# A change to a kernel

A Trainium2 kernel in raw Bass. Each change is traced through the code before it is run; then its result is given, and at the end why.

## The inputs

From the reference program:

~~~python
kernel_name = 'mk_gps_d1_gnn_r8_a39a78'
~~~

The reference program's inputs, by name, type and shape:

~~~text
x: float32 [6250, 256]
src: int32 [100000]
dst: int32 [100000]
L0_gnn_W: float32 [256, 256]
L0_gnn_conv_bias: float32 [256]
L0_gnn_ln_weight: float32 [256]
L0_gnn_ln_bias: float32 [256]
L0_gnn_prelu_a: float32 [1]
L0_mix_t: float32 [4]
L0_mix_w_qkv: float32 [256, 384]
L0_mix_mem_kv: float32 [2, 4, 32, 4]
L0_mix_w_out: float32 [128, 256]
L0_mix_b_out: float32 [256]
L0_mix_g_out: float32 [256]
L0_mix_g_pre: float32 [256]
L0_ffn_gamma: float32 [256]
L0_ffn_beta: float32 [256]
L0_ffn_Wr: float32 [256, 8]
L0_ffn_br: float32 [8]
L0_ffn_W1: float32 [8, 256, 512]
L0_ffn_b1: float32 [8, 512]
L0_ffn_W2: float32 [8, 512, 256]
L0_ffn_b2: float32 [8, 256]
~~~

## The kernel

This version passes the check below. Parts that the changes do not touch are left out, as marked.

~~~python
import concourse.bass as bass
from concourse import mybir
from contextlib import ExitStack
f32, i32, bf16, f16 = mybir.dt.float32, mybir.dt.int32, mybir.dt.bfloat16, mybir.dt.float16
i16 = mybir.dt.int16
ALU, ACT, AX = mybir.AluOpType, mybir.ActivationFunctionType, mybir.AxisListType
P = 128
N, E, D = 6250, 100000, 256
NX, HID, EPS = 8, 512, 1e-5
HEADS, DH, MEM = 4, 32, 4
KC = D // P
HC = HID // P
T = -(-N // P)
TAIL = N - (T - 1) * P
NP = T * P
GC = 4
GE = GC * P
NG = -(-E // GE)
GH = NG // 2
WIN = 96
NC = NG * GC
OHC = 14
# ... lines 23 to 27 left out
DBLK = ((0, 27), (27, 38), (38, 46), (46, 53), (53, 59), (59, 65), (65, 70), (70, 75))
ND = DBLK[-1][1]
NDB = len(DBLK)
DWB = (5, 5, 6, 7, 8, 8, 8, 9)
DW = max(DWB)
DLIM = P - DW
# ... lines 34 to 36 left out
assert all((d - 1) * -(-WIN // d) < WIN for d in DWB) and list(DWB) == sorted(DWB) and T * DW <= 512
GQ = NG - ND
FIRST = (1 - GQ) % 4
ZR = 6
WC = 2
NWC = -(-T // WC)
ACCW = N + P
assert ACCW >= (N // WIN + 1) * WIN and ND < GH and NG == 2 * GH and NG == 4 * T and NC % (2 * OHC) == 0 and T % 4 == 1
PADNODE = 8191
SW = -(-N // WIN)
NTILE = (2 * N + NX * (P - 1)) // P
# ... lines 48 to 63 left out
KS = 4
NKS = -(-T // KS)
def build(nc, a_x, a_src, a_dst, a_gw, a_cb, a_lnw, a_lnb, a_pre, a_wqkv, a_mk, a_mv, a_wout, a_bout,
# ... lines 67 to 72 left out
    with ExitStack() as ctx:
# ... lines 74 to 81 left out
        R1 = sb("R1", [P, T * D])
        R2 = sb("R2", [P, KC * NP])
        R3 = sb("R3", [P, KC * ACCW])
        RG = sb("RG", [P, 4 * W1ROW])
        x_all = R1[:, 0:T * D].rearrange("p (t f) -> p t f", f=D)
# ... lines 87 to 89 left out
        adj = [R1[:, b * T * P:(b + 1) * T * P].rearrange("p (j n) -> p j n", n=P) for b in range(2)]
# ... lines 91 to 98 left out
        grows = RG[:, 0:16 * D].rearrange("p (s f) -> p s f", f=D)
        dstrel = sb("dstrel", [P, NG + 1, GC])
        dslow = R1[:, T * P:T * P + NC].rearrange("p (g c) -> p g c", c=GC)
        dall = R1[:, 0:N]
# ... lines 103 to 132 left out
        cbf, lnwf, lnbf = (RG[:, 16 * D + KC * k:16 * D + KC * (k + 1)] for k in range(3))
# ... lines 134 to 137 left out
        dinv = sb("dinv", [P, T])
        rstd = sb("rstd", [P, T])
        zs_s = sb("zs_s", [P, T])
        zs_b = sb("zs_b", [P, T])
        cq = sb("cq", [P, T])
        x1s = sb("x1s", [P, T])
        x1b = sb("x1b", [P, T])
        ssq = sb("ssq", [P, T])
        sa = sb("sa", [P, T])
        sc = sb("sc", [P, T])
        sd = sb("sd", [P, T])
        slot = sb("slot", [P, 4, D])
        slotb = sb("slotb", [P, 2, D])
        kesl = sb("kesl", [P, 4, P])
        ksl, esl = kesl[:, 0:2, :], kesl[:, 2:4, :]
        qsl = esl
        qtl = vsl[:, :, 0:P]
        small = sb("small", [P, 64])
        S_t = sb("S_t", [P, 2, GC, WIN])
# ... lines 157 to 163 stand in the diff
            def done(self, ins):
                self.n = self.n + 1
                ins.then_inc(self.s, 1)
                self.eng.wait_ge(self.s, self.n)
        zflat = zrow[:, :, :].rearrange("p s f -> p (s f)")
        sflat = slot[:, :, :].rearrange("p s f -> p (s f)")
        dst_ld = zflat[:, 0:1024].bitcast(i32).rearrange("p (h e) -> p h e", h=2)
        dstf = zflat[:, 0:1024].rearrange("p (h e) -> p h e", h=2)
        src_ld = R3[:, 0:1024].bitcast(i32).rearrange("p (h e) -> p h e", h=2)
        srcf = R3[:, 0:1024].rearrange("p (h e) -> p h e", h=2)
        ends = R3[:, 1024:1024 + NC].bitcast(i32)
        hiI = R3[:, 2000:2000 + NC].bitcast(i32)
        loI = R3[:, 3000:3000 + NC].bitcast(i32)
        hiB = R3[:, 4000:4000 + NC // 2].bitcast(bf16)
        loB = R3[:, 4500:4500 + NC // 2].bitcast(bf16)
        relf = R3[:, 11600:12624].rearrange("p (h e) -> p h e", h=2)
        tmpf = sflat[:, 0:1024].rearrange("p (h e) -> p h e", h=2)
        dT = RG[:, 2048:2048 + NC].rearrange("p (g c) -> p g c", c=GC)
        slowT = RG[:, 2848:2848 + NC].rearrange("p (g c) -> p g c", c=GC)
# ... lines 183 to 200 left out
        ZG = ZD + ZA
        NZG = -(-(T - 1) // ZG)
# ... lines 203 to 215 left out
        with nc.Block(no_gpsimd_drain=True) as block:
# ... lines 217 to 226 left out
            dv = semaphore(phase, "p_dve_order")
# ... lines 228 to 255 left out
            tw = semaphore(phase, "p_table_written")
# ... lines 257 to 259 left out
            def _(sp):
# ... lines 261 to 264 left out
                for src_, dst_, sem_ in ((a_dst, dst_ld, d_in), (a_src, src_ld, e_in)):
                    for h, at in enumerate((0, E - FULL)):
                        sp.dma_start(dst_[0:GH, h, :], src_[at:at + FULL].rearrange("(p e) -> p e", e=GE)).then_inc(sem_, 16)
# ... lines 268 to 287 left out
                for g in range(NZG):
# ... lines 289 to 291 left out
                    sp.dma_start(table[lo * P:hi * P, :].rearrange("(t p) f -> p t f", p=P),
                                 x_all[:, lo:hi, :]).then_inc(tw, 16)
                sp.wait_ge(zd_ok, made(dve_tiles, T - 1))
                sp.wait_ge(za_ok, made(act_tiles, T - 1))
                sp.dma_start(table[(T - 1) * P:N, :], x_all[0:TAIL, T - 1, :]).then_inc(tw, 16)
# ... lines 297 to 299 left out
                sp.wait_ge(tw, 16 * (NZG + 1))
                sp.wait_ge(w_in, 16 * 12)
            @block.scalar
            def _(act):
# ... lines 304 to 313 left out
                def turned_out(dest, bank, h):
                    return act.activation(dest[:, h * GH:(h + 1) * GH, :].rearrange("p g c -> p c g"),
                                          ps[bank][:, 0:GC * GH].rearrange("p (c g) -> p c g", c=GC), ACT.Copy)
                for n, dest in enumerate((srci, dT)):
                    for h in range(2):
                        act.wait_ge(tr_ok, 2 * n + h + 1)
                        turned_out(dest, 2 * n + h, h).then_inc(tr_ev, 1)
# ... lines 321 to 346 left out
                for g in range(NZG):
# ... lines 348 to 367 left out
            def _(pool):
# ... lines 369 to 390 left out
                for _, g1, d in reversed(RUNS):
                    step(nc.gpsimd.affine_select(out=isd[:, 1:2], in_=isd[:, 1:2], compare_op=ALU.is_ge,
                                                 fill=float(-(-WIN // d)), base=-g1, pattern=[[0, 1]], channel_multiplier=1))
# ... lines 394 to 417 left out
                pool.wait_ge(tw, 16 * (NZG + 1))
                for q in range(EARLY):
                    for c in range(GC):
                        s = 4 * ((q + FIRST) % 4) + c
                        nc.gpsimd.indirect_dma_start(
                            out=grows[:, s, :], out_offset=None, in_=table,
# ... lines 424 to 490 left out
            def _(v):
# ... lines 492 to 495 left out
                ch = Chain(v, dv)
# ... lines 497 to 548 left out
                for g in range(NZG):
# ... lines 550 to 573 left out
                ch.done(nc.vector.tensor_tensor(tmpf[h, :, :], tmpf[h, :, :], relf[h, :, :], ALU.mult))
                ch.done(nc.vector.tensor_reduce(cols[h, 2:4], tmpf[h, :, :], AX.X, ALU.max))
                ch.done(nc.vector.tensor_tensor(cols[h, 2:3], cols[h, 2:3], isd[h, 1:2], ALU.mult))
                v.sem_inc(col_ok, 1)
                v.wait_ge(rel_ev, 2)
                v.wait_ge(tr_ev, 4)
                for g0, g1, d in RUNS:
                    nc.vector.tensor_scalar(slowT[:, g0:g1, :], dstrel[:, g0:g1, :], float(d), -1e6, ALU.is_lt, ALU.mult)
                ch.done(nc.vector.tensor_scalar(slowT[:, ND:NG, :], dstrel[:, ND:NG, :], float(WIN), -1e6, ALU.is_lt,
                                                ALU.mult))
                ch.done(nc.vector.tensor_tensor(slowT, slowT, dT, ALU.add))
                v.sem_inc(slow_ok, 1)
                v.wait_ge(bt_ok, 1)
                ch.done(nc.vector.tensor_copy(base_i[0:1, :], ps[6][0:1, 0:NG]))
                ch.done(nc.vector.tensor_scalar(off_i[0:1, :, :].rearrange("p c g -> p (c g)"), ps[7][0:1, 0:GC * GH], 0.0,
                                                float(DLIM), ALU.max, ALU.min))
                ch.done(nc.vector.tensor_copy(first_i[0:1, :], ps[7][0:1, GC * GH:(GC + 1) * GH]))
                ch.done(nc.vector.tensor_reduce(small[0:1, 0:1], ps[6][0:1, NG:2 * NG], AX.X, ALU.max))
                ch.done(nc.vector.tensor_scalar(flag_i[0:1, :], small[0:1, 0:1], float(WIN), None, ALU.is_ge))
                for p in range(BY_DVE):
# ... lines 594 to 599 stand in the diff
        negM = [small[:, 1:2], small[:, 2:3]]
        fade = [small[:, 3:4], small[:, 28:29]]
        ctx_s = slotb[:, 0, 0:P + 1]
        ks4 = kesl[:, :, :].rearrange("p s f -> p (s f)")
        cq_row = [zrow[:, 2 * k:2 * k + 2, :].rearrange("p s f -> p (s f)") for k in range(2)]
        et4 = zrow[:, 4:6, :].rearrange("p s f -> p (s f)")
        v4 = sflat[:, 0:KS * (P + 1)].rearrange("p (j e) -> p j e", j=KS)
        emk = small[:, 4:4 + MEM]
        emT = sb("emT", [MEM, P])
        mvT = sb("mvT", [MEM, P + 1])
        cn = slotb[:, 0, P:2 * P]
        cnT = slotb[:, 1, 0:P]
        key = dstrel[:, 0:ND, :].rearrange("p g c -> p (g c)")
        zero16 = slotb[:, 1, P:2 * P].bitcast(bf16)
        spare = sflat[:, KS * (P + 1):4 * D]
        hotk = [ohk[:, 0, :], ohk[:, 1, :], spare[:, 0:222].bitcast(bf16)[:, 0:T * DW],
                spare[:, 222:444].bitcast(bf16)[:, 0:T * DW]]
        hots = [ohs[:, 0, :], ohs[:, 1, :], ohs[:, 2, :], spare[:, 444:444 + P // 2].bitcast(bf16)]
# ... lines 618 to 629 stand in the diff
        BUILT = (0, 33, 47, 61, 74, 86, 95, 104, 112)
        USED = (33, 47, 61, 74, 86, 95, 104, 112, GQ - 2)
        def share(q, lo, hi, n):
            if not lo <= q < hi:
                return range(0)
            return range(n * (q - lo) // (hi - lo), n * (q - lo + 1) // (hi - lo))
        def quarter(seq, r):
            seq = list(seq)
            return seq[(len(seq) * r + 2) // 4:(len(seq) * (r + 1) + 2) // 4]
        def chunks(q):
            for (g0, g1), lo, hi in zip(DBLK, BUILT, BUILT[1:]):
                for m in share(q, lo, hi, (g1 - g0) * GC):
                    yield g0 * GC + m
        def products(q):
            for b in range(NDB):
                for j in share(q, USED[b], USED[b + 1], T):
# ... lines 646 to 652 stand in the diff
            return min(KS * k * P + KS * P, N) - KS * k * P
        def block_rows(b):
            return adj[b % 2][:, T - KC:T, :]
        def block_of(m):
            return next(b for b, (g0, g1) in enumerate(DBLK) if m < g1 * GC)
        phase = later
        with nc.Block(no_gpsimd_drain=True) as block:
            pe_done = semaphore(phase, "a_group_multiplied")
            s_ok = semaphore(phase, "a_onehots")
            acc_ok = semaphore(phase, "a_group_added")
            key_ok = semaphore(phase, "a_chunk_onehots")
            cnt_ps = semaphore(phase, "a_chunk_counted")
            cnt_ok = semaphore(phase, "a_chunk_added")
            clear = semaphore(phase, "a_counts_cleared")
            z_in = [semaphore(phase, f"a_z_rows{k}") for k in range(ZR)]
            z_used = semaphore(phase, "a_z_rows_used")
            blk_cp = semaphore(phase, "a_block_rows_copied")
            blk_t = semaphore(phase, "a_block_turned")
            blk_ok = semaphore(phase, "a_block_added")
# ... lines 672 to 678 left out
            v_ps = semaphore(phase, "a_values_psum")
# ... lines 680 to 706 left out
            root_in = semaphore(phase, "a_root_in")
            root_ok = semaphore(phase, "a_root_done")
            dv = semaphore(phase, "a_dve_order")
            gw_in = semaphore(phase, "a_late_weights_in")
            dr_ok = semaphore(phase, "a_dinv_rows_copied")
            dr_out = semaphore(phase, "a_dinv_rows_stored")
            da_in = semaphore(phase, "a_dinv_spread")
            @block.sync
            def _(sp):
                def z_rows(b, j):
                    i = b * T + j
                    if i >= ZR:
                        sp.wait_ge(z_used, i - ZR + 1)
                    n = P if j < T - 1 else TAIL
                    sp.dma_start(zrow[0:n, i % ZR, :], table[j * P:j * P + n, :]).then_inc(z_in[i % ZR], 16)
                def x_tile(t):
                    if t >= XR:
                        sp.wait_ge(res_ok, t - XR + 1)
                    if t < T - 1:
# ... lines 726 to 731 stand in the diff
                for k in range(NKS):
                    if k >= 2:
                        sp.wait_ge(k_ok, k - 1)
                    lo, n = KS * k * P, key_nodes(k)
                    sp.dma_start(cq_row[k % 2][:, 0:n],
                                 cflat[lo:lo + n].unsqueeze(0).to_broadcast([P, n])).then_inc(cr_in[k % 2], 16)
                sp.wait_ge(cx_ok, NKS + 1)
                for q in range(-2, GQ - 2):
                    for b, j in products(q + 2):
                        z_rows(b, j)
                    for t in share(q + 2, D0, D1, T):
                        x_tile(t)
                    if q == B1 + 6:
                        sp.wait_ge(dr_ok, 1)
                        sp.dma_start(dflat.rearrange("(t p) -> t p", p=P), ksl[0:T, 0, :]).then_inc(dr_out, 16)
# ... lines 747 to 757 stand in the diff
            def _(pool):
                for q in range(EARLY, GQ):
                    if q >= 4:
                        pool.wait_ge(pe_done, q - 3)
                    for c in range(GC):
                        s = 4 * ((q + FIRST) % 4) + c
                        nc.gpsimd.indirect_dma_start(
                            out=grows[:, s, :], out_offset=None, in_=table,
                            in_offset=bass.IndirectOffsetOnAxis(ap=srci[:, ND + q, c:c + 1], axis=0),
                        ).then_inc(got[s], 16)
            @block.tensor
            def _(pe):
                def aggregate(q, h):
                    if h == 0:
                        pe.wait_ge(s_ok, q + 1)
                        if q >= 2:
                            pe.wait_ge(acc_ok, q - 1)
                    for c in range(GC):
                        s = 4 * ((q + FIRST) % 4) + c
                        if h == 0:
                            pe.wait_ge(got[s], (q // 4) * 16 + 16)
                        last = nc.tensor.matmul(window(q % 2)[:, h, :], grows[:, s, h * P:(h + 1) * P],
                                                S_t[:, q % 2, c, :], start=c == 0, stop=c == GC - 1)
                    if h == KC - 1:
# ... lines 782 to 791 stand in the diff
                    pe.wait_ge(z_in[i % ZR], i // ZR * 16 + 16)
                    if j == 0:
                        pe.wait_ge(cnt_ok, DBLK[b][1] * GC)
                        if b > 0:
                            pe.wait_ge(blk_ok, b)
                    n = P if j < T - 1 else TAIL
                    nc.tensor.matmul(psD[:, 0:D], adj[b % 2][0:n, j, :], zrow[0:n, i % ZR, :], start=j == 0,
                                     stop=j == T - 1).then_inc(z_used, 1)
                def turn_block(b):
                    pe.wait_ge(blk_cp, b + 1)
                    for k in range(KC):
                        last = nc.tensor.transpose(psD[:, D + k * P:D + (k + 1) * P], block_rows(b)[:, k, :], ident[:, :])
                    last.then_inc(blk_t, 1)
                def keys(k):
                    if k >= 1:
                        pe.wait_ge(et_ok, k)
                    lo, n = KS * k * P, key_nodes(k)
                    for half in range(KC):
                        last = nc.tensor.matmul(psKT[:, 0:n], wqkv[:, half, P:2 * P], zT[:, half, lo:lo + n],
                                                start=half == 0, stop=half == KC - 1)
                    last.then_inc(k_ps, 1)
                def values(t):
                    if t >= KS:
                        pe.wait_ge(v_ok, t - KS + 1)
                    j = t % KS
# ... lines 817 to 819 left out
                    last.then_inc(v_ps, 1)
                def turn_exp(k):
                    pe.wait_ge(ex_ok, k + 1)
                    pe.wait_ge(k_top, k + 1)
                    for j, t in enumerate(key_tiles(k)):
# ... lines 825 to 827 left out
                def context(k):
                    pe.wait_ge(et_ok, k + 1)
                    pe.wait_ge(v_ok, key_tiles(k)[-1] + 1)
                    pe.wait_ge(cx_ok, k + 1)
                    tiles = key_tiles(k)
# ... lines 833 to 847 left out
                        pe.wait_ge(qt_ok, t)
                    nc.tensor.transpose(psT, ksl[:, t % 2, :], ident[:, :]).then_inc(qt_ps, 1)
                def attend(t):
                    pe.wait_ge(qt_ok, t + 1)
                    if t >= 1:
                        pe.wait_ge(o_ok, t)
                    nc.tensor.matmul(psO, qtl[:, t % 2, :], cw[:, :], start=True, stop=True).then_inc(o_ps, 1)
                def attention(q, r):
                    if q == 0 and r == 0:
                        nc.tensor.transpose(psT[0:T, :], cq[:, :], ident[:, :])
                        pe.wait_ge(mem_ok, 1)
                        nc.tensor.transpose(psKT[0:MEM, 0:P], emk, ident[:, :])
                        nc.tensor.transpose(psKT[0:MEM, P:2 * P], mvv[:, :], ident[:, :]).then_inc(pre_pe, 1)
                    if q == 0 and r == 3:
                        pe.wait_ge(pre_dve, 1)
                        nc.tensor.matmul(psC[:, 0:P + 1], emT[:, :], mvT[:, :], start=True, stop=True).then_inc(cx_ps, 1)
                    for k, at in key_turn(q, r):
                        if at == 0:
                            if k == 0:
                                pe.wait_ge(cr_ok, 1)
# ... lines 868 to 876 stand in the diff
                        nc.tensor.transpose(psT, cn, ident[:, :]).then_inc(mid_pe, 1)
                    if q == C1 + 2 and r == 2:
                        pe.wait_ge(mid_dve, 2)
                        nc.tensor.matmul(psO, cnT, wout[:, :], start=True, stop=True).then_inc(mid_pe, 1)
                        pe.wait_ge(mid_dve, 3)
                    if q == B1 + 1 and r == 0:
                        pe.wait_ge(qt_ok, T)
                        nc.tensor.transpose(psT[0:T, :], dinv[:, :], ident[:, :]).then_inc(mid_pe, 1)
                    for s in quarter(share(q, B0, B1, T + 3), r):
                        if s < T:
                            queries(s)
                        if 0 <= s - 2 < T:
                            flip(s - 2)
                        if 0 <= s - 3 < T:
                            attend(s - 3)
                for q in range(GQ):
                    if q in USED[1:-1]:
                        turn_block(USED.index(q) - 1)
                    for r in range(4):
# ... lines 896 to 903 left out
            @block.scalar
            def _(act):
                def wipe(b, j, n):
                    return act.activation(adj[b % 2][:, j:j + n, :], iwin[:, :].unsqueeze(1).to_broadcast([P, n, P]),
                                          ACT.Copy, scale=0.0)
                def wipe_used(b, zc):
                    lo, n = zc * WC, min(WC, T - zc * WC)
                    act.wait_ge(z_used, b * T + lo + n)
                    wipe(b, lo, n).then_inc(clear, 1)
                def keys_exp(k):
                    act.wait_ge(m_ok, k + 2)
                    n = key_nodes(k)
                    act.activation(fade[k % 2], negM[k % 2], ACT.Exp, scale=-1.0, bias=negM[(k + 1) % 2])
                    act.activation(ks4[:, 0:n], ks4[:, 0:n], ACT.Exp, bias=negM[(k + 1) % 2]).then_inc(ex_ok, 1)
                def exp_out(k):
                    act.wait_ge(et_ps, k + 1)
                    act.wait_ge(cx_ps, k + 1)
                    if key_nodes(k) == KS * P:
                        act.activation(et4, psKT[:, :], ACT.Copy).then_inc(et_ok, 1)
                    else:
                        act.activation(et4[0:TAIL, 0:P], psKT[0:TAIL, 0:P], ACT.Copy).then_inc(et_ok, 1)
                def values_out(t):
                    act.wait_ge(v_ps, t + 1)
                    act.wait_ge(cx_ps, t // KS + 1)
                    act.activation(v4[:, t % KS, 0:P], psV[:, t % KS * P:(t % KS + 1) * P], ACT.Copy,
                                   scale=cq[:, t:t + 1]).then_inc(v_ok, 1)
                def q_power(t):
                    act.wait_ge(q_sub, t + 1)
                    act.activation(qsl[:, t % 2, :], qsl[:, t % 2, :], ACT.Exp, scale=cq[:, t:t + 1]).then_inc(q_exp, 1)
                def qt_out(t):
                    act.wait_ge(qt_ps, t + 1)
                    if t >= 2:
                        act.wait_ge(o_ps, t - 1)
                    act.activation(qtl[:, t % 2, :], psT, ACT.Copy).then_inc(qt_ok, 1)
                def square(t):
                    act.wait_ge(o_ok, t + 1)
                    act.activation(halved(junk), o_tile(t), ACT.Square,
                                   accum_out=ssq[:, t:t + 1]).then_inc(sq_ok, 1)
                    act.wait_ge(sq_ok, t + 1)
                def x_plus_norm(t):
                    act.wait_ge(xs_in[t % XR], t // XR * 16 + 16)
                    act.activation(xring[t % XR], xring[t % XR], ACT.Identity, scale=x1s[:, t:t + 1],
                                   bias=x1b[:, t:t + 1]).then_inc(xb_ok, 1)
                act.wait_ge(m_ok, 1)
# ... lines 948 to 955 stand in the diff
                for q in range(GQ):
                    if q in USED[1:] and USED.index(q) - 1 < NDB - 2:
                        b = USED.index(q) - 1
                        act.wait_ge(blk_t, b + 1)
                        for zc in (NWC - 2, NWC - 1):
                            wipe_used(b, zc)
                    for r in range(4):
                        for b, j in quarter(products(q), r):
                            if b < NDB - 2 and j % WC == WC - 1 and j < T - 2:
                                wipe_used(b, j // WC)
# ... lines 966 to 977 stand in the diff
                            if s < T:
                                q_power(s)
                            if 0 <= s - 4 < T:
                                square(s - 4)
                        if q == B1 and r == 0:
                            square(T - 1)
                            act.wait_ge(root_in, 1)
                            act.activation(sa[:, :], sc[:, :], ACT.Sqrt).then_inc(root_ok, 1)
                        for t in quarter(share(q, D0, D1, T), r):
                            x_plus_norm(t)
            @block.vector
            def _(v):
                ch = Chain(v, dv)
                def onehots(q):
                    if q >= 2:
                        v.wait_ge(pe_done, q - 1)
                    nc.vector.tensor_tensor(
                        S_t[:, q % 2, :, :], dstrel[:, ND + q, :].unsqueeze(2).to_broadcast([P, GC, WIN]),
                        iwin[:, 0:WIN].unsqueeze(1).to_broadcast([P, GC, WIN]), ALU.is_equal).then_inc(s_ok, 1)
                def add(q, blocks):
                    at = nc.vector.value_load(base_i[0:1, ND + q:ND + q + 1], min_val=0, max_val=N)
                    v.wait_ge(pe_done, q + 1)
# ... lines 1000 to 1003 left out
                    win = acc[:, :, bass.ds(at, WIN)]
                    nc.vector.tensor_tensor(win, win, window(q % 2), ALU.add).then_inc(acc_ok, 1)
                def add_block(b, groups):
                    at = nc.vector.value_load(first_i[0:1, DBLK[b][0]:DBLK[b][0] + 1], min_val=0, max_val=N - 1)
                    v.wait_ge(blk_t, b + 1)
                    v.wait_ge(acc_ok, groups)
                    win = acc[:, :, bass.ds(at, P)]
                    nc.vector.tensor_tensor(win, win, halved(psD[:, D:2 * D]), ALU.add).then_inc(blk_ok, 1)
                def chunk_onehots(m):
                    if m >= 4:
                        v.wait_ge(cnt_ps, m - 3)
                    wide = T * DWB[block_of(m)]
                    nc.vector.tensor_scalar(hotk[m % 4][:, 0:wide], iokey[:, 0:wide], key[:, m:m + 1], None, ALU.is_equal)
                    nc.vector.tensor_scalar(hots[m % 4], iokey[:, 0:P], slo[:, m:m + 1], None,
                                            ALU.is_equal).then_inc(key_ok, 1)
                def chunk_add(m):
                    b = block_of(m)
                    at = nc.vector.value_load(off_i[0:1, m % GC, m // GC:m // GC + 1], min_val=0, max_val=DLIM)
                    v.wait_ge(cnt_ps, m + 1)
# ... lines 1023 to 1032 stand in the diff
                    v.wait_ge(k_ps, k + 1)
                    v.wait_ge(cr_in[k % 2], k // 2 * 16 + 16)
                    if k >= 1:
                        v.wait_ge(et_ps, k)
                    nc.vector.tensor_tensor(ks4[:, 0:n], psKT[:, 0:n], cq_row[k % 2][:, 0:n], ALU.mult).then_inc(k_ok, 1)
                    v.wait_ge(k_ok, k + 1)
                    nc.vector.tensor_reduce(ktop, ks4[:, 0:n], AX.X, ALU.max).then_inc(k_top, 1)
                    v.wait_ge(k_top, k + 1)
                    nc.vector.scalar_tensor_tensor(negM[(k + 1) % 2], ktop, -1.0, negM[k % 2], ALU.mult,
                                                   ALU.min).then_inc(m_ok, 1)
                    v.wait_ge(m_ok, k + 2)
                def context_added(k):
                    v.wait_ge(cx_ps, k + 2)
                    v.wait_ge(ex_ok, k + 1)
                    v.wait_ge(cx_ok, k + 1)
                    nc.vector.scalar_tensor_tensor(ctx_s, ctx_s, fade[k % 2], psC[:, 0:P + 1], ALU.mult,
                                                   ALU.add).then_inc(cx_ok, 1)
                def heads(ap):
                    return ap.rearrange("p (h d) -> p h d", h=HEADS)
                def top(t):
# ... lines 1053 to 1073 left out
                    nc.vector.tensor_tensor(heads(ksl[:, t % 2, :]), heads(qsl[:, t % 2, :]),
                                            tot(t).unsqueeze(2).to_broadcast([P, HEADS, DH]), ALU.mult).then_inc(q_n, 1)
                def out_row(t):
                    v.wait_ge(o_ps, t + 1)
                    nc.vector.tensor_tensor(o_tile(t), halved(psO), halved(bout[:, :]), ALU.add).then_inc(o_ok, 1)
                def attention_norm(t):
                    nc.vector.scalar_tensor_tensor(o_tile(t), o_tile(t), rs[:, t:t + 1], halved(gout[:, :]), ALU.mult,
                                                   ALU.mult).then_inc(on_ok, 1)
                def residual(t):
                    v.wait_ge(xb_ok, t + 1)
                    v.wait_ge(on_ok, t + 1)
                    nc.vector.tensor_tensor(o_tile(t), o_tile(t), halved(xring[t % XR]), ALU.add).then_inc(res_ok, 1)
                def attention(q, r):
                    if q == 0 and r == 2:
                        v.wait_ge(pre_pe, 1)
                        nc.vector.tensor_copy(emT[:, :], psKT[0:MEM, 0:P])
                        nc.vector.tensor_copy(mvT[:, 0:P], psKT[0:MEM, P:2 * P]).then_inc(pre_dve, 1)
                    if q == 1 and r == 0:
                        v.wait_ge(cx_ps, 1)
                        nc.vector.tensor_copy(ctx_s, psC[:, 0:P + 1]).then_inc(cx_ok, 1)
# ... lines 1094 to 1100 stand in the diff
                        ch.done(nc.vector.reciprocal(ktop, ctx_s[:, P:P + 1]))
                        ch.done(nc.vector.tensor_scalar(cn, ctx_s[:, 0:P], ktop, float(DH) ** -0.5, ALU.mult,
                                                        ALU.mult))
                        for h in range(HEADS):
                            mine = slice(h * DH, (h + 1) * DH)
                            if h > 0:
                                last = nc.vector.memset(cn[mine, 0:h * DH], 0.0)
                            if h < HEADS - 1:
                                last = nc.vector.memset(cn[mine, (h + 1) * DH:P], 0.0)
                        ch.done(last)
                        v.sem_inc(mid_dve, 1)
                    if q == C1 + 1 and r == 2:
                        v.wait_ge(mid_pe, 1)
                        ch.done(nc.vector.tensor_copy(cnT, psT))
                        v.sem_inc(mid_dve, 1)
                    if q == C1 + 2 and r == 2:
                        v.wait_ge(mid_pe, 2)
                        ch.done(nc.vector.tensor_copy(cw[:, :], psO))
                        v.sem_inc(mid_dve, 1)
                    for s in quarter(share(q, B0, B1, T + 3), r):
# ... lines 1121 to 1151 left out
                    if q == GQ - 1 and r == 3:
# ... lines 1153 to 1158 left out
                wide = slot[:, :, :].rearrange("p s f -> p (s f)")
                part, high = wide[:, 0:MD].bitcast(i32), wide[:, 2 * D:2 * D + MD]
# ... lines 1161 to 1180 left out
                for q in range(GQ):
# ... lines 1182 to 1184 left out
                    for r in range(4):
# ... lines 1186 to 1192 left out
                        if r == 2 and q + 1 < GQ:
                            onehots(q + 1)
                add(GQ - 1, blocks)
                add_block(NDB - 1, GQ)
# ... lines 1197 to 1202 left out
            dv = semaphore(phase, "s_dve_order")
# ... lines 1204 to 1207 left out
            def _(sp):
                flag = nc.sync.value_load(flag_i[0:1, 0:1], min_val=0, max_val=1)
                with nc.sync.If(flag > 0):
                    sp.wait_ge(acc_ok, GQ)
# ... lines 1212 to 1214 left out
            def _(pool):
                flag = nc.gpsimd.value_load(flag_i[0:1, 0:1], min_val=0, max_val=1)
                with nc.gpsimd.If(flag > 0):
                    pool.wait_ge(acc_ok, GQ)
                    with nc.gpsimd.Fori(0, NG) as g:
# ... lines 1220 to 1223 left out
                        pool.sem_inc(turns, 1)
                        for c in range(GC):
                            nc.gpsimd.indirect_dma_start(
                                out=grows[:, c, :], out_offset=None, in_=table,
                                in_offset=bass.IndirectOffsetOnAxis(ap=idxb[:, c:c + 1], axis=0),
                            ).then_inc(rows_in[c], 16)
                        for c in range(GC):
                            pool.wait_ge(rows_in[c], g * 16 + 16)
            @block.tensor
            def _(pe):
                flag = nc.tensor.value_load(flag_i[0:1, 0:1], min_val=0, max_val=1)
                with nc.tensor.If(flag > 0):
                    with nc.tensor.Fori(0, NG) as g:
                        for c in range(GC):
                            pe.wait_ge(rows_in[c], g * 16 + 16)
                        for c in range(GC):
                            pe.wait_ge(rows_in[c], g * 16 + 16)
                        pe.sem_inc(turns, 1)
                        with nc.tensor.Fori(0, SW) as w:
# ... lines 1243 to 1249 stand in the diff
            def _(v):
                v.wait_ge(acc_ok, GQ)
                v.wait_ge(blk_ok, NDB)
                v.sem_inc(sum_ok, 1)
                flag = nc.vector.value_load(flag_i[0:1, 0:1], min_val=0, max_val=1)
                with nc.vector.If(flag > 0):
                    v.wait_ge(slow_in, 16)
                    with nc.vector.Fori(0, NG) as g:
                        nc.vector.tensor_copy(dcur, dslow[:, bass.ds(g, 1), :].rearrange("p g c -> p (g c)"))\
                            .then_inc(dv, 1)
                        v.wait_ge(dv, g * (2 * SW + 1) + 1)
                        v.sem_inc(turns, 1)
                        with nc.vector.Fori(0, SW) as w:
                            nc.vector.tensor_tensor(S_t[:, 0, :, :], dcur.unsqueeze(2).to_broadcast([P, GC, WIN]),
                                                    iwin[:, 0:WIN].unsqueeze(1).to_broadcast([P, GC, WIN]),
                                                    ALU.is_equal).then_inc(hot_ok, 1)
                            v.wait_ge(hot_ok, g * SW + w + 1)
# ... lines 1267 to 1273 stand in the diff
            aw, bw = small[:, 20:22], small[:, 22:24]
            tot2, side = small[:, 24:26], small[:, 26:27]
            wrg = RG[:, 3 * D:3 * D + KC * NX].rearrange("p (k e) -> p k e", k=KC)
            iox16 = RG[:, 2700:2700 + P * OHC // 2].bitcast(bf16).rearrange("p (j c) -> p j c", c=OHC)
            betas = RG[:, 3600:3600 + KC * P].rearrange("p (k n) -> p k n", k=KC)
            c0 = small[:, 40:40 + NX]
            w2_sb = R3[:, 0:NX * HC * D].rearrange("p (e h f) -> p e h f", e=NX, h=HC)
            room = NX * HC * D
            def lanes(k):
                return R3[:, room + k * T * NX:room + (k + 1) * T * NX].rearrange("p (t e) -> p t e", e=NX)
            L, M1, M2, MM, LA, LB, LC, LD = (lanes(k) for k in range(8))
            rt = R3[:, room + 8 * T * NX:]
            top, sec, w1c, w2c = rt[:, 0:T], rt[:, T:2 * T], x1s, x1b
            r8, eb = rt[:, 2 * T:2 * T + NX], rt[:, 2 * T + NX:2 * T + 2 * NX]
            tl, cumt = rt[:, 2 * T + 2 * NX:2 * T + 3 * NX], rt[:, 2 * T + 3 * NX:2 * T + 4 * NX]
            cum2, perT = rt[:, 2 * T + 4 * NX:2 * T + 5 * NX], rt[0:T, 2 * T + 5 * NX:2 * T + 6 * NX]
            mask, eidf = rt[:, 160:160 + NSTEP], rt[0:1, 288:288 + NSTEP]
            past = slot[0:1, :, :].rearrange("p s f -> p (s f)")[:, 0:NSTEP * (NX - 1)].rearrange("p (t e) -> p t e", e=NX - 1)
            posf = rt[:, 500:500 + 2 * T]
            pos_i, part_i = (rt[:, 600 + 100 * k:600 + 100 * k + 2 * T].bitcast(i32) for k in range(2))
# ... lines 1294 to 1319 left out
            w1_sb = R1[:, 0:NX * W1ROW].rearrange("p (e f) -> p e f", e=NX)
# ... lines 1321 to 1345 left out
            dv = semaphore(phase, "r_dve_order")
# ... lines 1347 to 1376 left out
            def _(sp):
# ... lines 1378 to 1385 left out
                def load_w2(e):
                    at = e * HC * D
                    sp.wait_ge(px_ok, min(NPAIR, -(-(at + HC * D) // (2 * P))) if at + HC * D <= N else NPAIR)
                    sp.dma_start(R3[:, at:at + HC * D], a_w2[:, at:at + HC * D]).then_inc(w2_in, 16)
# ... lines 1390 to 1421 left out
            def _(pe):
# ... lines 1423 to 1432 left out
                pe.wait_ge(gw_in, 16 * 4)
# ... lines 1434 to 1566 left out
            def _(v):
                ch = Chain(v, dv)
# ... lines 1569 to 1585 left out
                v.wait_ge(gw_in, 16 * 4)
# ... lines 1587 to 1605 left out
                ch.done(nc.vector.tensor_tensor(tot2, means, cbf[:, :], ALU.add))
# ... lines 1607 to 1627 left out
                ch.done(nc.vector.tensor_scalar(aw, lnwf[:, :], d2, None, ALU.mult))
                ch.done(nc.vector.scalar_tensor_tensor(bw, cbf[:, :], mu, aw, ALU.subtract, ALU.mult))
                ch.done(nc.vector.scalar_tensor_tensor(bw, lnbf[:, :], side, bw, ALU.mult, ALU.add))
# ... lines 1631 to 1744 left out
                def place(r):
# ... lines 1746 to 1748 left out
                    wide, tall = [P, NTILE, OHC], [P, P, OHC]
                    nc.vector.tensor_tensor(hi1[r % 2], hi16[:, here].unsqueeze(1).to_broadcast(wide), iox16[:, 0:NTILE, :],
# ... lines 1751 to 1753 left out
                    nc.vector.tensor_tensor(hv1[r % 2], hi1[r % 2], code[:, here].unsqueeze(1).to_broadcast(wide),
# ... lines 1755 to 1797 left out
            dv = semaphore(phase, "e_dve_order")
# ... lines 1799 to 1890 left out
            def _(v):
                ch = Chain(v, dv)
# ... lines 1893 to 1991 left out
~~~

## The check

Each version is built for the chip and then run in the instruction-level simulator with its race detector on. The run must end, and the outputs must be finite and agree with the reference within bounds. A version can fail by a data race, a semaphore race, a deadlock, NaN or inf, wrong values, a read of memory that it has not written, or a refusal by the build. The simulator fills memory that was never written with NaN and refuses most reads of bytes that still belong to an earlier tile. The race detector takes semaphore waits and drains, with what follows from them, as order. Queue order serves between TensorE's matmuls and transposes, except in the row-tile case below; on another engine it does not order a compute instruction's write after an earlier compute instruction's read, whatever the distance. It also counts as data races, when nothing orders them, two engines on one PSUM bank and 32-partition quadrant, reads included; two matmuls from different row tiles of one tiling mode into one bank and quadrant; and two Pool instructions in which different Q7 cores both read or both write the same 16 partitions, the cores being counted from each operand's start partition. A wait on an engine's compute instruction covers its earlier compute instructions. Most reads of SBUF or PSUM bytes last written under another tensor's name are refused, padding included.

## Change 1, to the kernel above

~~~diff
--- before.py
+++ after.py
@@ -157,7 +157,7 @@
         idxb = small[:, 56:60].bitcast(i32)
         ps = [ctx.enter_context(nc.psum_tensor(f"ps{i}", [P, 512], f32)) for i in range(8)]
         def window(k):
-            return ps[k][:, 0:KC * WIN].rearrange("p (h w) -> p h w", h=KC)
+            return ps[0][:, k * KC * WIN:(k + 1) * KC * WIN].rearrange("p (h w) -> p h w", h=KC)
         class Chain:
             def __init__(self, eng, s, start=0):
                 self.eng, self.s, self.n = eng, s, start
@@ -594,6 +594,8 @@
                     lo, hi = 2 * p * P, (2 * p + 2) * P
                     v.wait_ge(zt_ok, p + 1)
                     nc.vector.tensor_copy(acc[:, :, lo:hi], zT[:, :, lo:hi])
+                v.wait_ge(tw, 16 * (NZG + 1))
+                nc.vector.memset(R1[:, 0:T * P], 0.0)
         over(phase)
         rs = cq
         ktop = small[:, 0:1]
@@ -618,12 +620,12 @@
         xring = [slot[:, 0, :], slot[:, 1, :], slotb[:, 0, :]]
         XR = len(xring)
         junk = slotb[:, 1, 0:P].bitcast(bf16)
-        psK = [ps[2], ps[3]]
+        psK = [ps[1], ps[2], ps[3]]
         psD = ps[4]
         psKT, psV = ps[5], ps[6]
         psQ, psT, psO = ps[5][:, 0:P], ps[6][:, 0:P], ps[7][:, 0:D]
         psC = ps[7]
-        K0, KD = 8, 9
+        K0, KD, KL = 8, 9, 11
         C1 = 32
         B0, B1 = 35, 88
         D0, D1 = 91, GQ - 2
@@ -646,7 +648,7 @@
                     yield b, j
         def key_turn(q, r):
             at = 4 * q + r - K0
-            return [(k, at - KD * k) for k in range(NKS) if 0 <= at - KD * k <= KD]
+            return [(k, at - KD * k) for k in range(NKS) if 0 <= at - KD * k <= KL]
         def key_tiles(k):
             return range(KS * k, min(KS * k + KS, T))
         def key_nodes(k):
@@ -726,6 +728,9 @@
                         sp.dma_start(xring[t % XR], a_x[t * P:(t + 1) * P, :]).then_inc(xs_in[t % XR], 16)
                     else:
                         sp.dma_start(xring[t % XR][0:TAIL, :], a_x[t * P:N, :]).then_inc(xs_in[t % XR], 16)
+                for dest, source in ((cbf, a_cb), (lnwf, a_lnw), (lnbf, a_lnb)):
+                    sp.dma_start(dest[:, :], source.rearrange("(k p) -> p k", p=P),
+                                 allow_slow_non_contiguous=True).then_inc(gw_in, 16)
                 sp.wait_ge(cr_ok, 1)
                 sp.dma_start(cflat.rearrange("(t p) -> t p", p=P), ks4[0:T, 0:P]).then_inc(cr_out, 16)
                 sp.wait_ge(cr_out, 16)
@@ -747,11 +752,8 @@
                 sp.wait_ge(dr_out, 16)
                 sp.wait_ge(blk_t, NDB - 1)
                 sp.dma_start(dall, dflat[0:N].unsqueeze(0).to_broadcast([P, N])).then_inc(da_in, 16)
-                sp.wait_ge(pe_done, GQ - 2)
+                sp.wait_ge(pe_done, GQ - 3)
                 sp.dma_start(gw, a_gw.rearrange("(k p) n -> p k n", p=P)).then_inc(gw_in, 16)
-                for dest, source in ((cbf, a_cb), (lnwf, a_lnw), (lnbf, a_lnb)):
-                    sp.dma_start(dest[:, :], source.rearrange("(k p) -> p k", p=P),
-                                 allow_slow_non_contiguous=True).then_inc(gw_in, 16)
                 sp.wait_ge(gw_in, 16 * 4)
                 sp.wait_ge(da_in, 16)
             @block.gpsimd
@@ -782,10 +784,10 @@
                         last.then_inc(pe_done, 1)
                 def count(m):
                     pe.wait_ge(key_ok, m + 1)
-                    if m >= 2:
-                        pe.wait_ge(cnt_ok, m - 1)
+                    if m >= 3:
+                        pe.wait_ge(cnt_ok, m - 2)
                     wide = T * DWB[block_of(m)]
-                    nc.tensor.matmul(psK[m % 2][:, 0:wide], hots[m % 4], hotk[m % 4][:, 0:wide], start=True,
+                    nc.tensor.matmul(psK[m % 3][:, 0:wide], hots[m % 4], hotk[m % 4][:, 0:wide], start=True,
                                      stop=True).then_inc(cnt_ps, 1)
                 def product(b, j):
                     i = b * T + j
@@ -868,9 +870,9 @@
                             keys(k)
                         if 1 <= at <= len(key_tiles(k)):
                             values(KS * k + at - 1)
-                        if at == 4:
+                        if at == 6:
                             turn_exp(k)
-                        if at == 7:
+                        if at == 9:
                             context(k)
                     if q == C1 + 1 and r == 2:
                         pe.wait_ge(mid_dve, 1)
@@ -948,8 +950,7 @@
                 act.activation(emk, mk[:, :], ACT.Exp, bias=negM[0]).then_inc(mem_ok, 1)
                 act.wait_ge(pre_pe, 1)
                 act.activation(ks4[0:T, 0:P], psT[0:T, :], ACT.Copy).then_inc(cr_ok, 1)
-                for b in range(2):
-                    wipe(b, 0, T).then_inc(clear, 1)
+                wipe(1, 0, T).then_inc(clear, 1)
                 def block_out(b):
                     act.wait_ge(z_used, (b + 1) * T)
                     act.activation(block_rows(b), halved(psD[:, 0:D]), ACT.Copy).then_inc(blk_cp, 1)
@@ -966,12 +967,12 @@
                             if j == T - 1:
                                 block_out(b)
                         for k, at in key_turn(q, r):
-                            if at == 3:
+                            if at == 4:
                                 keys_exp(k)
-                            if at == 5:
+                            if 4 <= at < 4 + len(key_tiles(k)):
+                                values_out(KS * k + at - 4)
+                            if at == 7:
                                 exp_out(k)
-                                for t in key_tiles(k):
-                                    values_out(t)
                         for s in quarter(share(q, B0, B1, T + 3), r):
                             if 0 <= s - 2 < T:
                                 qt_out(s - 2)
@@ -1023,10 +1024,11 @@
                     if m >= 1:
                         v.wait_ge(cnt_ok, m)
                     if m == DBLK[b][0] * GC:
-                        v.wait_ge(clear, b + 1 if b < 2 else 2 + (b - 1) * NWC)
+                        if b >= 1:
+                            v.wait_ge(clear, 1 if b == 1 else 1 + (b - 1) * NWC)
                     wide = DWB[b]
                     win = adj[b % 2][:, :, bass.ds(at, wide)]
-                    nc.vector.tensor_tensor(win, win, psK[m % 2][:, 0:T * wide].rearrange("p (j w) -> p j w", w=wide),
+                    nc.vector.tensor_tensor(win, win, psK[m % 3][:, 0:T * wide].rearrange("p (j w) -> p j w", w=wide),
                                             ALU.add).then_inc(cnt_ok, 1)
                 def keys_scaled(k):
                     n = key_nodes(k)
@@ -1094,7 +1096,7 @@
                     for k, at in key_turn(q, r):
                         if at == 2:
                             keys_scaled(k)
-                        if at == 8:
+                        if at == 11:
                             context_added(k)
                     if q == C1 and r == 2:
                         v.wait_ge(cx_ok, NKS + 1)
@@ -1243,7 +1245,7 @@
                             pe.wait_ge(hot_ok, g * SW + w + 1)
                             for h in range(KC):
                                 for c in range(GC):
-                                    last = nc.tensor.matmul(window(2)[:, h, :], grows[:, c, h * P:(h + 1) * P],
+                                    last = nc.tensor.matmul(window(0)[:, h, :], grows[:, c, h * P:(h + 1) * P],
                                                             S_t[:, 0, c, :], start=c == 0, stop=c == GC - 1)
                             last.then_inc(prod_ok, 1)
             @block.vector
@@ -1267,7 +1269,7 @@
                             nc.vector.tensor_scalar(dcur, dcur, float(-WIN), None, ALU.add).then_inc(dv, 1)
                             v.wait_ge(prod_ok, g * SW + w + 1)
                             win = acc[:, :, bass.ds(w * WIN, WIN)]
-                            nc.vector.tensor_tensor(win, win, window(2), ALU.add).then_inc(dv, 1)
+                            nc.vector.tensor_tensor(win, win, window(0), ALU.add).then_inc(dv, 1)
                             v.wait_ge(dv, g * (2 * SW + 1) + w * 2 + 3)
                             v.sem_inc(sum_ok, 1)
                 v.sem_inc(agg_ok, 1)
~~~

### Trace

1. The diff, hunk by hunk.
- `window(k)`: from `ps[k]` columns 0:192 to `ps[0]` columns `k*192:(k+1)*192`. Touches banks 0 and 1, `aggregate`, `add`.
- First block, VectorE: new `v.wait_ge(tw, 16 * (NZG + 1))` and a memset of `R1[:, 0:T * P]`, which is `adj[0]`.
- `psK` becomes banks 1, 2, 3. New constant `KL = 11`.
- `key_turn`: upper bound `KL` for `KD`.
- SP: loads of `cbf`, `lnwf`, `lnbf` on `gw_in` move to the start of the block.
- SP: the `gw` load waits `pe_done >= GQ - 3`, formerly `GQ - 2`.
- `count`: three slots, `cnt_ok >= m - 2`.
- TensorE: `turn_exp` at 6, `context` at 9.
- ScalarE: only `adj[1]` is wiped at the start, one `clear` increment fewer.
- ScalarE: `keys_exp` at 4, `values_out` at 4 to 7, `exp_out` at 7.
- `chunk_add`: `clear` counts lowered by one, none for `b = 0`; `psK[m % 3]`.
- VectorE: `context_added` at 11.
- Slow path: `window(2)` becomes `window(0)`, twice.

2. Constants: T = 49, NG = 196, ND = 75, GQ = 121, NKS = 13, `KC * WIN` = 192. Window 0 is columns 0:192 and window 1 is columns 192:384 of `ps[0]`, both on all 128 partitions. Both fit in 512 columns, and each matmul output of 96 columns stays inside the bank, so the operands are legal.

3. Writers and readers of the windows. `aggregate(q, h)` writes `window(q % 2)[:, h, :]` after `pe.wait_ge(s_ok, q + 1)` and, for q ≥ 2, `pe.wait_ge(acc_ok, q - 1)`. `add(q)` reads `window(q % 2)` after `v.wait_ge(pe_done, q + 1)` and increments `acc_ok`.
- q = 1: TensorE waits `s_ok >= 2` only, and writes columns 192:384. `add(0)` reads columns 0:192 after `pe_done >= 1`.
- q = 2: TensorE waits `acc_ok >= 1`, covering `add(0)`. `add(1)` reads the bank after `pe_done >= 2`.
- q = 60: waits `acc_ok >= 59`, covering `add(58)`, not `add(59)`.
- q = 120: waits `acc_ok >= 119`, covering `add(118)`, not `add(119)`.
These waits keep `aggregate(q)` from `add(q - 2)`, the same columns. In the passing code `add(q - 1)` was in the other bank; now it shares bank 0 and all four quadrants.

4. Does `s_ok` close the pair `aggregate(q)`, `add(q - 1)`? A wait on a VectorE instruction covers the earlier ones, so `s_ok >= q + 1` covers `add(q - 1)` only if that add is issued before `onehots(q)`. `onehots(q + 1)` is issued in trip q at `r == 2`. After the loop stands `add(GQ - 1, blocks)`, so `add(120)` comes after trip 120 while `onehots(120)` came in trip 119. The in-loop call of `add` is in lines left out (1182 to 1192). The tail call matches an add of group q − 1 inside trip q, and trip q comes after `onehots(q)` in trip q − 1. With that lag the VectorE order is `onehots(1)`, `add(0)`, `onehots(2)`, `add(1)`, and `s_ok >= 2` does not cover `add(0)`. The wait inside `onehots(q)`, `pe_done >= q - 1`, agrees: it lets the one-hots of q be built before group q − 1 is multiplied.

5. Does the other direction close it, `add(q - 1)` after all of `aggregate(q)`? Its printed wait is `pe_done >= q`, the end of group q − 1 only. Lines 1000 to 1003 of `add` are left out. Other waits on TensorE (`cnt_ps`, `k_ps`, `o_ps`) fall in some trips only. `chunks(q)` is empty from q = 112, `BUILT[-1]`; the keys end near q = 31 and the queries at B1 = 88. For q = 114 to 119 the printed VectorE code has no other TensorE wait: `residual` waits on ScalarE and VectorE, and the last in-loop `blk_t` belongs to block 6, turned at q = 112. The wait in `onehots(q + 1)` is `pe_done >= q`, no further. In the reverse direction, `aggregate(q)` at h = 1 has no wait of its own. The Trainium skill, page "PSUM — Partial Sum Buffer", states that a TensorE write and a VectorE read on one bank and quadrant collide even on disjoint columns, and the check counts this. The pair is unordered on the printed lines: a PSUM bank conflict, possible from `aggregate(1)` against `add(0)`.

6. Written-bits in bank 0. The same page warns that a first matmul clears the bits of the whole bank, not the data. Each `(q, h)` group runs c = 0 to 3 in one loop with `start=c == 0`, so no two groups are open together, and finished sums stay readable. The values would hold; only the conflict remains.

7. `psK`. `count(m)` writes slot `m % 3` after `cnt_ok >= m - 2`, meaning `chunk_add(m - 3)` is done. m = 3 uses slot 0 after `chunk_add(0)`; m = 299 uses slot 2 after `chunk_add(296)`. Bank 1 is no longer a window. `wide` is at most 441 columns. `hots[m % 4]` keeps `cnt_ps >= m - 3`. Closed by the `cnt_ok` wait.

8. The memset. `R1[:, 0:6272]` overlaps `x_all`, which the table DMAs read; each increments `tw`, and the new wait takes all `NZG + 1`. The engines' own accesses to `x_all` that produce the rows precede those DMAs through the SP waits such as `zd_ok` and `za_ok`, partly left out. The memset carries no semaphore, and its first reader `chunk_add(0)` now has no `clear` wait. Order comes from the block's end, and again from printed waits: `chunk_onehots(0)`, later on VectorE, increments `key_ok`, `count(0)` waits `key_ok >= 1` and increments `cnt_ps`, and `chunk_add(0)` waits `cnt_ps >= 1`. This closes the memset against `chunk_add(0)`.

9. `clear` counts, NWC = 25. One initial increment serves b = 1. Block 2 needs 1 + 25 = 26, all wipes of block 0; block 7 needs 1 + 150 = 151, after wipes of blocks 0 to 5, the last wiped since `b < NDB - 2`. The totals match.

10. Moved loads. `cbf`, `lnwf`, `lnbf` are RG columns 4096:4102, beyond `grows` (0:4096), `dT` and `slowT` (ending 3632). `gw_in` still reaches 64 and every printed wait asks for 64. Other users of those columns are left out.

11. `gw` after `pe_done >= 118` covers groups up to 117. FIRST = (1 − 121) mod 4 = 0, so groups 118, 119, 120 use slot sets 2, 3, 0. Set 1, columns 1024:2048, is last read by group 117, so a `gw` placed there is covered. The definition of `gw` is left out.

12. Key schedule, turn = 8 + 9k + at. `keys(k + 1)` at 9k + 17 shares a turn with `context(k)` and follows it, k ascending; it waits `et_ok >= k + 1`, given at 9k + 15, which frees `psKT`. `context_added(k)` at 9k + 19 precedes `keys_scaled(k + 1)` in the same turn, so `fade[k % 2]` is read before its rewrite two groups later. `context(k + 1)` waits `cx_ok >= k + 2`, given earlier. Last: 127 = 4·31 + 3, before C1 at r = 2. No cycle appears.

13. `psV`, bank 6. `values(t)` waits `v_ok >= t - 3`. Values at 1 to 4 write the bank; `values_out` of the first tile now runs at 4 after `v_ps >= 4k + 1` only, while the fourth tile's matmul writes the same bank. `keys_exp(k)` before it waits `m_ok >= k + 2`, which reaches back to `k_ps`, earlier than the values. Formerly `exp_out`'s `et_ps` wait covered all four. `cx_ps >= k + 1` is also earlier. A second bank conflict, ScalarE read against TensorE write, first at k = 0, turn 12 (q = 3).

14. Slow path. `window(0)` is ordered by `hot_ok`, `prod_ok` and `dv` as before, after `acc_ok >= GQ`.

15. Weighing. No build refusal or deadlock was found. The bank 0 conflict of steps 3 to 5 recurs across the trips and may be met from q = 1; it leans slightly on unprinted lines. The bank 6 conflict of step 13 follows from printed waits and is met at q = 3. The memset order is a lesser possibility of the same kind. The version is expected to fail with a data race, a PSUM bank conflict.

Verdict before the run: it fails with a data race (chance of passing: 4 in 100).

### Result

The version failed with a data race.

~~~text
PsumBankConflict: PSUM bank conflict (core 0): DVE READ(ps0) and the earlier PE WRITE(ps0) both use PSUM bank 0, partitions 0-31, and nothing orders them: the earlier instruction is PE instruction #944 and engine DVE is only synchronized with PE instructions through #935.
Prior Instruction I-3829 :  PE Matmult out=[dt.float32@ps0_set+288:[[512, 128], [1, 96]]] in=[dt.float32@S_t_set+672:[[768, 128], [1, 96]], dt.float32@RG_set+1920:[[4112, 128], [1, 128]]] start_tensor_calc=False stop_tensor_calc=True tile_size=(128, 128) tile_position=(0, 0)  update:S[a_group_multiplied]++1
Current Instruction I-9182 : DVE TensorTensor out=[dt.float32@R3_set:R[DVE_tmp_9185][[12756, 128], [6378, 2], [1, 96]]] in=[dt.float32@R3_set:R[DVE_tmp_9185][[12756, 128], [6378, 2], [1, 96]], dt.float32@ps0_set:[[512, 128], [1, 192]]] op=AluOpType.add  update:S[a_group_added]++1
~~~

## Trying a fix

Steps 3 to 5 found it: the PE write at `ps0` offset 288 (window 1, h = 1) updates `a_group_multiplied`; the DVE read is window 0's `add`, covered only through #935. Separate window banks leave `psK` two. Step 13's bank 6 overlap needs all `v_ps` counts of the group.

~~~diff
--- before.py
+++ after.py
@@ -158,5 +158,5 @@
         ps = [ctx.enter_context(nc.psum_tensor(f"ps{i}", [P, 512], f32)) for i in range(8)]
         def window(k):
-            return ps[0][:, k * KC * WIN:(k + 1) * KC * WIN].rearrange("p (h w) -> p h w", h=KC)
+            return ps[k][:, 0:KC * WIN].rearrange("p (h w) -> p h w", h=KC)
         class Chain:
             def __init__(self, eng, s, start=0):
@@ -621,5 +621,5 @@
         XR = len(xring)
         junk = slotb[:, 1, 0:P].bitcast(bf16)
-        psK = [ps[1], ps[2], ps[3]]
+        psK = [ps[2], ps[3]]
         psD = ps[4]
         psKT, psV = ps[5], ps[6]
@@ -785,8 +785,8 @@
                 def count(m):
                     pe.wait_ge(key_ok, m + 1)
-                    if m >= 3:
-                        pe.wait_ge(cnt_ok, m - 2)
+                    if m >= 2:
+                        pe.wait_ge(cnt_ok, m - 1)
                     wide = T * DWB[block_of(m)]
-                    nc.tensor.matmul(psK[m % 3][:, 0:wide], hots[m % 4], hotk[m % 4][:, 0:wide], start=True,
+                    nc.tensor.matmul(psK[m % 2][:, 0:wide], hots[m % 4], hotk[m % 4][:, 0:wide], start=True,
                                      stop=True).then_inc(cnt_ps, 1)
                 def product(b, j):
@@ -926,5 +926,5 @@
                         act.activation(et4[0:TAIL, 0:P], psKT[0:TAIL, 0:P], ACT.Copy).then_inc(et_ok, 1)
                 def values_out(t):
-                    act.wait_ge(v_ps, t + 1)
+                    act.wait_ge(v_ps, key_tiles(t // KS)[-1] + 1)
                     act.wait_ge(cx_ps, t // KS + 1)
                     act.activation(v4[:, t % KS, 0:P], psV[:, t % KS * P:(t % KS + 1) * P], ACT.Copy,
@@ -1029,5 +1029,5 @@
                     wide = DWB[b]
                     win = adj[b % 2][:, :, bass.ds(at, wide)]
-                    nc.vector.tensor_tensor(win, win, psK[m % 3][:, 0:T * wide].rearrange("p (j w) -> p j w", w=wide),
+                    nc.vector.tensor_tensor(win, win, psK[m % 2][:, 0:T * wide].rearrange("p (j w) -> p j w", w=wide),
                                             ALU.add).then_inc(cnt_ok, 1)
                 def keys_scaled(k):
~~~

Windows 0 and 1 return to banks 0 and 1, where `acc_ok >= q - 1` is enough, and counts alternate over banks 2 and 3 with the matching wait. `values_out` starts after the group's last value matmul, which waits on nothing from that group's `values_out`, so no cycle arises. `context(k)` already holds back the next group's values. The main remaining risk is the earlier `gw` load, whose place is left out, followed by the unprinted lines around the new key schedule. Chance of passing: 77 in 100.

The patched version passed the check.

The run confirms the patched version as a whole, in the simulator and not on a chip. It cures the reported conflict by separating the banks and adds no order there. It gives up the shared window bank and the third count slot, with its overlap. The `v_ps` wait gives up the overlap of a group's first copies with its later value matmuls; no run tested it alone. The forecast's worry about `gw` rests on left-out lines.

## Why change 1 failed

The rule that decides the case is in the message and in the Trainium skill, page "PSUM — Partial Sum Buffer": two engines on one bank and quadrant must be ordered, even on disjoint columns. Before the change `ps[k]` kept consecutive groups in banks 0 and 1. By that page a chip is harmed when the accesses overlap: a collision error and mostly wrong reads (not run on a chip).

The trace in hindsight. Steps 3 to 5 decided it. Step 3's "waits `s_ok >= 2` only" is false: `aggregate(1)` also waits `got[s] >= 16` for s = 4 to 7, which orders gathers, not `add(0)`. Step 4 inferred the place of `add` from the tail call, the in-loop call being left out; the message agrees with the lag.

The second fault of step 13, on `psV`, was not reported. The patched version mends it: `values_out` there waits `v_ps >= key_tiles(t // KS)[-1] + 1`, all values of the group. The old wait was not run alone past the first fault.

Steps 8, 10 and 11 rested on left-out lines. The patched version keeps the memset, the moved loads and the earlier `gw` wait, and the check found no fault in them there.

To carry over. When a change packs two alternating PSUM buffers into one bank, or moves a PSUM read earlier, recheck the waits per bank and quadrant rather than per column range: the write of trip q must then be ordered with the read of trip q − 1, not just q − 2.
